# A change to a kernel

A Trainium2 kernel in raw Bass. Each change is traced through the code before it is run; then its result is given, and at the end why.

## The inputs

From the reference program:

~~~python
kernel_name = 'mk_conv_attn_hybrid_d2_conv_nchw96_f8f633'
~~~

The reference program's inputs, by name, type and shape:

~~~text
x: float32 [8, 96, 64, 64]
L0_conv_ln1_g: float32 [96]
L0_conv_ln1_b: float32 [96]
L0_conv_skip_scale: float32 [96]
L0_conv_ln2_g: float32 [96]
L0_conv_ln2_b: float32 [96]
L0_conv_skip_scale2: float32 [96]
L0_conv_in_proj_w: float32 [384, 96]
L0_conv_conv2d_w: float32 [192, 1, 3, 3]
L0_conv_conv2d_b: float32 [192]
L0_conv_x_proj_w: float32 [4, 38, 192]
L0_conv_dt_projs_w: float32 [4, 192, 6]
L0_conv_dt_projs_b: float32 [4, 192]
L0_conv_A_logs: float32 [768, 16]
L0_conv_Ds: float32 [768]
L0_conv_out_norm_g: float32 [192]
L0_conv_out_norm_b: float32 [192]
L0_conv_out_proj_w: float32 [96, 192]
L0_conv_cab_w1: float32 [32, 96, 3, 3]
L0_conv_cab_b1: float32 [32]
L0_conv_cab_w2: float32 [96, 32, 3, 3]
L0_conv_cab_b2: float32 [96]
L0_conv_ca_w1: float32 [3, 96, 1, 1]
L0_conv_ca_b1: float32 [3]
L0_conv_ca_w2: float32 [96, 3, 1, 1]
L0_conv_ca_b2: float32 [96]
L1_attn_Wqkv: float32 [96, 288]
L1_attn_bqkv: float32 [288]
L1_attn_Wff: float32 [96, 96]
L1_attn_bff: float32 [96]
L1_ffn_W1: float32 [384, 96]
L1_ffn_b1: float32 [384]
L1_ffn_W2: float32 [96, 384]
L1_ffn_b2: float32 [96]
~~~

## The kernel

This version passes the check below. Parts that the changes do not touch are left out, as marked.

~~~python
import concourse.bass as bass
import numpy as np
from concourse import mybir
from contextlib import ExitStack
F32 = mybir.dt.float32
BF16 = mybir.dt.bfloat16
F16 = mybir.dt.float16
F8 = mybir.dt.float8e5
ALU = mybir.AluOpType
ACT = mybir.ActivationFunctionType
AX_X = mybir.AxisListType.X
NB, C, H, W = 8, 96, 64, 64
L = H * W
DI = 2 * C
DA = 128
DR = DI - DA
NS = 16
# ... lines 18 to 21 left out
PIECE = DT0 + 2 * RANK
# ... lines 23 to 30 left out
CH = 512
NCH = L // CH
RPC = CH // W
SC = 1024
NSC = L // SC
PAD = W + 2
CRR = 16
# ... lines 38 to 43 left out
BRING = 2
# ... lines 45 to 47 left out
POOLED = (2, 5, 7, 10, 13, 15)
# ... lines 49 to 54 left out
def column_map():
    at, cols = 0, {}
# ... lines 57 to 63 left out
    ):
        cols[name] = (at, shape)
        at += int(np.prod(shape))
    return cols, at
def phase_columns():
    at, cols = 0, {}
    for name, shape in (("w_in", (512,)), ("w_x3", (NDIR, 3, XR3)), ("cab1", (3, C)), ("cab2", (3, C))):
        cols[name] = (at, shape)
        at += int(np.prod(shape))
    return cols, at
def setup_columns():
    at, cols = 0, {}
    for name, shape in (("conv_w", (9,)), ("a_log", (6, NS)), ("ds", (2, NDIR)), ("dt_w", (8, 128)), ("sel", (2, NS)), ("w1_t", (HID,)), ("w2_t", (MT, C))):
        cols[name] = (at, shape)
        at += int(np.prod(shape))
    return cols, at
def build(nc, x, weights, phase_weights, setup_weights, out, gate_dram, gn_dram):
    bc_dram = nc.dram_tensor("bc", (NDIR, 2, NS, L), F32, kind="Internal").ap()
    cols, n_cols = column_map()
# ... lines 83 to 86 left out
    def put(name, shape, dt):
        size = int(np.prod(shape[1:])) * (4 if dt == F32 else 2 if dt in (BF16, F16) else 1)
        t = nc.alloc_sbuf_tensor_at(name, shape, dt, offset=place[0])
        place[0] += (size + 31) // 32 * 32
        return t
    wt = put("wt", [128, n_cols], F32)
    conv_w = put("conv_w", [128, 9], F32)
    d_diag = put("d_diag", [128, 2, 128], F32)
# ... lines 95 to 100 stand in the diff
    b1_q8 = put("b1_q8", [128, MT], F8)
    b2_q8 = put("b2_q8", [C, 1], F8)
    b1_q = put("b1_q", [128, MT], F32)
    b2_q = put("b2_q", [C, 1], F32)
    carry = put("carry", [128, NS], F32)
# ... lines 106 to 115 left out
    def col(name, p=128, i=None):
        first, shape = cols[name]
        ap = wt[0:p, first:first + int(np.prod(shape))]
        if len(shape) == 2:
            ap = ap.rearrange("p (a b) -> p a b", a=shape[0])
        if len(shape) == 3:
            ap = ap.rearrange("p (a b c) -> p a b c", a=shape[0], b=shape[1])
        return ap if i is None else ap[:, i:i + 1]
    def phase_col(t, name, p=128):
        first, shape = pcols[name]
        first -= post_col if first >= post_col else x3_col if first >= x3_col else 0
        ap = t[0:p, first:first + int(np.prod(shape))]
# ... lines 128 to 132 left out
    def scol(t, name, p=128):
        first, shape = scols[name]
# ... lines 135 to 149 left out
    ua = big("ua", 0)
    ur = big("ur", KB16)
# ... lines 152 to 156 left out
    hi, mid, low = ([at(f"{n}{i}", [PIECE, L], BF16, o) for i, o in enumerate(where)]
                    for n, where in (("hi", (B1, 4 * KB16)), ("mid", (B1 + HALF, 4 * KB16 + HALF)),
                                     ("low", (C0 + 512 + 4096, 5 * KB16))))
    ya = big("ya", 4 * KB16)
    yr = big("yr", 5 * KB16)
    KB4 = SC * 4
    scan_place = iter(range(B0, B0 + 64 * KB4, KB4))
    def scan_buf(name, ring=None):
        first = [next(scan_place) for _ in range(ring or 1)][0]
# ... lines 166 to 169 left out
    yrc = big("yrc", 0, DR)
    sqa = big("sqa", KB16)
    sqr = big("sqr", 2 * KB16, DR)
    rs = big("rs", 3 * KB16)
    gate_a2 = big("gate_a2", B0)
    gate_r2 = big("gate_r2", B1, DR)
    gn_2 = big("gn_2", B2, C)
    x1 = big("x1", KB16, C)
    cen2 = big("cen2", 2 * KB16, C)
    sq2 = big("sq2", 3 * KB16, C)
    rs2 = big("rs2", 0, C)
# ... lines 181 to 187 left out
    x2 = x1
# ... lines 189 to 207 left out
    with ExitStack() as ctx:
        ps2 = [ctx.enter_context(nc.psum_tensor(f"ps{i}", [128, SC], F32)) for i in range(4)]
        ps = [[t[:, s * CH:(s + 1) * CH] for s in range(SLOTS)] for t in ps2]
        names = """w_loaded w_in_loaded post_w_loaded setup_act setup_dve setup_pool setup_d
        x_nat_in x_tok_in gn_stats gn_dve mean_mm gn_mm gn_act scales_ready x_turned gn_scaled gn_ready
        ln1_mean_mm ln1_centered ln1_squared ln1_var_mm ln1_log ln1_rsqrt ln1_unit ln1_ready pads_zero
        xi_mm xi_out xr_mm xr_out za_mm za_out zr_mm zr_out gn_stored gates_ready gates_stored
        conv_mm u_ready conv_r ur_ready xp_mm xp_hi xp_out xp_rest xp_mid xp_low
        parts_zero bc_stored parts_in
# ... lines 217 to 223 stand in the diff
        t1_mean_mm t1_centered t1_squared t1_var_mm t1_log t1_rsqrt tn_ready tn_one kv_mm kv_copied kvt_mm
        kvt_out m_mm m_out f_mm f_out attn_mm x3_ready
        t2_mean_mm t2_centered t2_squared t2_var_mm t2_log t2_rsqrt q1_ready h_mm h_half h_biased h_quant
        y_mm y_half y_biased y_ready stored""".split()
        S = {n: ctx.enter_context(nc.semaphore(n)) for n in names}
# ... lines 229 to 236 left out
        with nc.Block() as block:
            @block.sync
            def _(sp):
                sp.dma_start(wt[:, :], weights).then_inc(S["w_loaded"], 16)
# ... lines 241 to 245 left out
            def _(act):
                act.wait_ge(S["w_loaded"], 64 + 16 * GROUPS)
                nc.scalar.activation(a_neg[:, :, :], scol(setup, "a_log"), ACT.Exp).then_inc(S["setup_act"], 1)
            @block.vector
# ... lines 250 to 255 stand in the diff
                src = scol(setup, "dt_w", XR3)
                nc.vector.tensor_copy(dt_w[:, 0, :, :], src).then_inc(S["setup_dve"], 1)
                dve.wait_ge(S["setup_dve"], 1)
                nc.vector.tensor_tensor(dt_r[:, :, :], src, dt_w[:, 0, :, :], ALU.subtract).then_inc(S["setup_dve"], 1)
# ... lines 260 to 263 left out
                nc.vector.tensor_reduce(d_sum[:, :], scol(setup, "ds"), AX_X, ALU.add).then_inc(S["setup_d"], 1)
                dve.wait_ge(S["setup_d"], 1)
                for i in range(2):
                    nc.vector.tensor_scalar(d_diag[:, i, :], col("ident"), d_sum[:, i:i + 1], None, ALU.mult)
# ... lines 268 to 275 left out
                nc.vector.tensor_scalar(a_neg[:, :, :], a_neg[:, :, :], -1.0, None, ALU.mult)
                dve.wait_ge(S["setup_pool"], 1)
                w3 = phase_col(w_x3_sb, "w_x3")
                for g in range(2):
                    for order in range(2):
                        for i, src, lo_p, hi_p in ((order, order, 0, 128),
                                                   (2 + order, 2, DR * order, DR * order + DR)):
                            for to, st, first, count in ((NS * g, 2 * g, 3 * NS * order, NS),
                                                         (C_ROW + NS * g, 2 * g + 1, 3 * NS * order, NS),
                                                         (DT0 + RANK * g, 2 * g + order, 6 * NS, RANK)):
                                nc.vector.tensor_copy(w_xp[lo_p:hi_p, i, to:to + count],
                                                      w3[lo_p:hi_p, st, src, first:first + count])
# ... lines 288 to 293 left out
        def sl(j):
            return slice(j * CH, (j + 1) * CH) if isinstance(j, int) else bass.ds(j * CH, CH)
        def rows(j, by=0):
            return slice(j * RPC + by, j * RPC + by + RPC) if isinstance(j, int) else bass.ds(j * RPC + by, RPC)
        def rc(ap):
            return ap.rearrange("p (r w) -> p r w", w=W)
        def staggered(*stages):
            for t in range(NCH + max(lag for lag, _ in stages)):
                for lag, stage in sorted(stages, key=lambda s: -s[0]):
                    if 0 <= t - lag < NCH:
                        stage(t - lag)
        def wait_free(eng, freed, j, slots=1):
            if j >= slots:
                eng.wait_ge(freed, j - slots + 1)
        def ln_sum(pe, j, src, ready, bank, freed, done):
            pe.wait_ge(ready, j + 1)
            wait_free(pe, freed, j)
            pe.matmul(bank[0:C, :], col("ones_c", C), src[0:C, sl(j)], start=True, stop=True).then_inc(done, 1)
        def ln_center(dve, j, src, bank, mean_mm, cen, centered):
            dve.wait_ge(mean_mm, j + 1)
            dve.tensor_tensor(cen[:, sl(j)], src[0:C, sl(j)], bank[0:C, :], ALU.subtract).then_inc(centered, 1)
        def ln_square(act, j, cen, centered, sq, squared):
            act.wait_ge(centered, j + 1)
            act.activation(sq[:, sl(j)], cen[:, sl(j)], ACT.Square).then_inc(squared, 1)
        def ln_root(act, j, bank, var_mm, root, logged, done, p=C):
            act.wait_ge(var_mm, j + 1)
            act.activation(root[:, sl(j)], bank[0:p, :], ACT.Ln, bias=col("eps", p)).then_inc(logged, 1)
            act.wait_ge(logged, j + 1)
            act.activation(root[:, sl(j)], root[:, sl(j)], ACT.Exp, scale=-0.5).then_inc(done, 1)
        def ln_unit(dve, j, cen, root, rooted, unit, done):
            dve.wait_ge(rooted, j + 1)
            dve.tensor_tensor(unit[0:C, sl(j)], cen[:, sl(j)], root[:, sl(j)], ALU.mult).then_inc(done, 1)
        def prep_a(img):
            bank = dict(zip(("turn0", "turn1", "mean", "za", "var", "zr", "xi", "xr"), sum(ps, [])))
            with nc.Block() as block:
                @block.sync
                def _(sp):
                    sp.dma_start(w_in_sb[:, :], phase_weights[:, 0:x3_col]).then_inc(S["w_in_loaded"], 16)
                    sp.wait_ge(S["gn_ready"], NCH)
# ... lines 333 to 338 left out
                        pool.tensor_tensor(conv_diag[:, t, :], col("ident"), conv_w[:, t:t + 1].broadcast_to([128, 128]),
                                           ALU.mult)
                @block.scalar
                def _(act):
                    ln_exp_tables(act)
                    act.wait_ge(S["gn_mm"], 1)
                    act.activation(gn_small[:, 0:32], bank["xr"][0:C, 32:64], ACT.Ln,
                                   bias=col("eps", C)).then_inc(S["gn_act"], 1)
# ... lines 347 to 349 left out
                    def affine(j):
                        act.wait_ge(S["ln1_unit"], j + 1)
                        act.activation(cen1[:, sl(j)], cen1[:, sl(j)], ACT.Identity, bias=col("ln1", C, 1),
                                       scale=col("ln1", C, 0)).then_inc(S["ln1_ready"], 1)
                    def z_out(j):
                        act.wait_ge(S["za_mm"], j + 1)
                        act.copy(gate_a[:, sl(j)], bank["za"]).then_inc(S["za_out"], 1)
                        act.wait_ge(S["zr_mm"], j + 1)
                        act.copy(gate_r[:, sl(j)], bank["zr"][0:DR, :]).then_inc(S["zr_out"], 1)
# ... lines 359 to 363 left out
                def _(dve):
                    for j in range(NCH):
                        dve.bn_stats(rs1[:, 8 * j:8 * j + 6], x_nat[:, sl(j)]).then_inc(S["gn_stats"], 1)
                    dve.wait_ge(S["gn_stats"], NCH)
# ... lines 368 to 373 left out
                    dve.scalar_tensor_tensor(rs1[:, 67:68], rs1[:, 66:67], rs1[:, 66:67], rs1[:, 65:66],
                                             ALU.mult, ALU.add).then_inc(S["gn_dve"], 1)
# ... lines 376 to 379 left out
                    dve.scalar_tensor_tensor(gn_small[:, 32:64], bank["xr"][0:C, 0:32], -1.0, gn_small[:, 0:32],
                                             ALU.mult, ALU.mult).then_inc(S["scales_ready"], 1)
                    dve.wait_ge(S["scales_ready"], 1)
                    def normalise(j):
                        four = lambda ap: ap.rearrange("p (g t) -> p g t", g=4)
                        scale = gn_small[:, 4 * j:4 * j + 4].unsqueeze(2).broadcast_to([C, 4, 128])
# ... lines 386 to 405 left out
                def _(pe):
# ... lines 407 to 416 left out
                    def turn(j):
                        wait_free(pe, S["gn_scaled"], j, 2)
                        for q in range(4):
                            mm = pe.transpose(bank[f"turn{j % 2}"][0:C, q * 128:(q + 1) * 128], x_tok[:, 4 * j + q, :],
# ... lines 421 to 446 left out
        def prep_b():
            xp_bank = [ps[2 + i // SLOTS][i % SLOTS] for i in range(2 * SLOTS)]
            with nc.Block() as block:
# ... lines 450 to 484 left out
                def _(pe):
# ... lines 486 to 496 left out
                    for i in range(2 * NCH):
# ... lines 498 to 504 left out
                        else:
                            by_col = ua[:, :].rearrange("p (h w) -> p w h", w=W)[:, rows(j), :]
# ... lines 507 to 510 left out
                def _(act):
                    act.sem_inc(S["u_ready"], SLOTS)
                    with act.Fori(0, NCH // SLOTS) as pair_of:
# ... lines 514 to 523 left out
                        act.activation(ur[0:DR, part], conv_acc[0:DR, part], ACT.Silu,
                                       bias=col("conv_b", 128, 1)[0:DR, :])
                        turned = ur[DR:128, :].rearrange("p (w h) -> p h w", h=H)[:, bass.ds(pair_of * CRR, CRR), :]
                        act.activation(turned, rc(conv_acc[DR:128, part]), ACT.Silu,
                                       bias=col("conv_b", 128, 1)[DR:128, :]).then_inc(S["ur_ready"], 1)
                    def take(i):
# ... lines 530 to 535 left out
                        act.copy(xf, xp_bank[i % (2 * SLOTS)][0:XROWS, :]).then_inc(S["xp_out"], 1)
                    def middle(i):
                        o, j = divmod(i, NCH)
                        act.wait_ge(S["xp_rest"], i + 1)
                        act.copy(mid[o][:, sl(j)], rest[:, i % SLOTS, :]).then_inc(S["xp_mid"], 1)
# ... lines 541 to 546 left out
                def _(dve):
                    with dve.Fori(0, CONVR) as j:
                        acc = rc(conv_acc[:, bass.ds(j * CRC, CRC)])
                        for t in range(9):
                            tap = pad[1][:, bass.ds(j * CRR + t // 3, CRR), t % 3:t % 3 + W]
                            weight = col("conv_wr")[:, t:t + 1]
                            if t == 0:
                                dve.tensor_scalar(acc, tap, weight, None, ALU.mult).then_inc(S["conv_r"], 1)
# ... lines 555 to 576 left out
        def scan():
            pb, pc, py = ps2[0:2], ps2[2], ps2[3]
            def chunk_at(T, c):
                return c if T < 3 else NSC - 1 - c
            def span(first, n):
                return slice(first, first + n)
            def chunk(t, T, at):
                if T % 3 == 1:
                    return t[:, :].rearrange("p (h w) -> p w h", w=W)[:, span(at * (SC // H), SC // H), :]
                return t[:, span(at * SC, SC)]
            def like(t, T):
                return t.rearrange("p (w h) -> p w h", h=H) if T % 3 == 1 else t
# ... lines 589 to 602 left out
            with nc.Block() as block:
                @block.sync
                def _(sp):
                    def spread_row(T, at, kind, n, dst, landed):
                        if T % 3 < 2:
                            sp.dma_start(dst, bc_dram[2 * (T // 3) + kind, T % 3, n:n + 1, span(at * SC, SC)]
                                         .broadcast_to([128, SC])).then_inc(S[landed], 16)
                        else:
                            for h in range(2):
                                sp.dma_start(dst[DR * h:DR * h + DR, :],
                                             bc_dram[2 * (T // 3) + kind, h, n:n + 1, span(at * SC, SC)]
                                             .broadcast_to([DR, SC])).then_inc(S[landed], 16)
# ... lines 615 to 630 left out
                    def late(i):
                        if i < 4:
                            to_rows(sp, 1, 1, i // 2, i % 2).then_inc(S["bc_stored"], 16)
                        else:
                            p = (i - 4) // 4
                            which = to_parts if i % 2 == 0 else to_parts_dt
                            which(sp, 1, p, i // 2 % 2, (hi, mid, low)[p]).then_inc(S["parts_in"], 16)
# ... lines 638 to 644 left out
                def _(pe):
                    pe.sem_inc(S["summed"], CREDIT)
                    def spread(T, at, bank, n):
                        first = (0, 128, 64)[T % 3]
                        own = slice(0, 3 * NS) if T == 0 else slice(0, XR3)
                        for q in range(2):
                            mm = pe.matmul(bank[:, q * CH:(q + 1) * CH], sel[own, n, first:first + 128],
                                           part_cols(at, 2 * (T // 3), q, own), start=True, stop=True)
                        return mm
                    def pre_dt(T, at):
# ... lines 655 to 657 left out
                        for q in range(2):
                            for i, (k, w) in enumerate(ways):
                                for p in range(3):
                                    mm = pe.matmul(pc[:, q * CH:(q + 1) * CH], dt_w[own, p, w, :],
                                                   part_cols(at, k, q, own), start=(i == 0 and p == 0),
                                                   stop=(i == len(ways) - 1 and p == 2))
                        mm.then_inc(S["pre_mm"], 1)
                    def add_up(g, n):
                        if n == 0:
                            pe.wait_ge(S["y_taken"], g + CREDIT)
                        pe.wait_ge(S["weighted"], g * NS + n + 1 + CREDIT)
                        for q in range(2):
                            mm = pe.matmul(py[:, q * CH:(q + 1) * CH], col("ident"),
                                           state[:, slot(g, n), q * CH:(q + 1) * CH],
                                           start=(n == 0), stop=False)
                        mm.then_inc(S["summed"], 1)
# ... lines 674 to 683 stand in the diff
                                mm = pe.matmul(o, d_diag[:, T // 2, :] if T in (0, 2) else col("ident"),
                                               old[:, sl(2 * at + q)], start=False, stop=True)
                        return mm
                    def steps(T, c, previous, following):
                        g = c + T * NSC
                        at = chunk_at(T, c)
                        for n in range(NS):
# ... lines 691 to 693 left out
                            for m in SUMS_AT[n]:
                                if n >= OWN_FROM:
                                    add_up(g, m)
                                elif previous:
# ... lines 698 to 710 left out
                def _(act):
                    ln_exp_tables(act)
                    for q in ("carried", "y_taken"):
                        act.sem_inc(S[q], CREDIT)
                    def take_y(T, at, g):
                        if g == 0:
# ... lines 717 to 723 stand in the diff
                        act.copy(carry[:, n:n + 1], state[:, slot(g, n), last:last + 1]).then_inc(S["carried"], 1)
                    def softplus_abs(T, g):
                        bias = col("dt_b", 128, T)
                        act.wait_ge(S["pre_mm"], g + 1)
                        act.activation(zexp[:, :], pc[:, :], ACT.Abs, bias=bias).then_inc(S["dt_abs"], 1)
                    def softplus_relu(T, g):
                        act.activation(relu_v[:, :], pc[:, :], ACT.Relu, bias=col("dt_b", 128, T))\
                           .then_inc(S["dt_relu"], 1)
                    def softplus_exp(g):
                        act.wait_ge(S["dt_abs"], g + 1)
                        act.activation(zexp[:, :], zexp[:, :], ACT.Exp, scale=-1.0).then_inc(S["dt_exp"], 1)
                    def softplus_one(g):
                        act.wait_ge(S["dt_exp"], g + 1)
                        act.wait_ge(S["dt_relu"], g + 1)
                        act.activation(pc[:, :], zexp[:, :], ACT.Identity, bias=col("one")).then_inc(S["dt_one"], 1)
                    def softplus_ln(g):
                        act.wait_ge(S["dt_low"], g + 1)
                        act.activation(zexp[:, :], zexp[:, :], ACT.Ln, bias=col("one")).then_inc(S["dt_ln"], 1)
                    def delta_out(g):
                        act.wait_ge(S["du_ready"], g + 1)
                        act.wait_ge(S["decayed"], g * NS)
                        act.copy(delta[:, :], pc[:, :]).then_inc(S["delta_ready"], 1)
                    def steps(T, c, previous, following):
                        g = c + T * NSC
                        for n in range(NS):
# ... lines 749 to 751 left out
                            act.activation(pb[n % 2][:, :] if n in POOLED else decay[:, n % 2, :], delta[:, :], ACT.Exp,
                                           scale=a_neg[:, T, n:n + 1]).then_inc(S["decayed"], 1)
# ... lines 754 to 777 left out
                    act.copy(delta[:, :], pc[:, :]).then_inc(S["delta_ready"], 1)
# ... lines 779 to 782 left out
                def _(dve):
# ... lines 784 to 793 left out
                    def softplus_sum(g):
                        dve.wait_ge(S["dt_high"], g + 1)
                        dve.wait_ge(S["dt_ln"], g + 1)
                        dve.tensor_tensor(pc[:, :], zexp[:, :], pc[:, :], ALU.add).then_inc(S["delta_sum"], 1)
# ... lines 798 to 840 left out
                    dve.tensor_tensor(du[:, :], pc[:, :], u_of(0, 0), ALU.mult).then_inc(S["du_ready"], 1)
                    each_chunk(steps)
                @block.gpsimd
                def _(pool):
                    pool.sem_inc(S["weighted"], CREDIT)
                    pool.sem_inc(S["dbu_pooled"], CREDIT)
                    def times_b(T, c, i):
# ... lines 848 to 850 left out
                        last = POOLED[i - BRING] if i >= BRING else POOLED[i - BRING] - NS
                        pool.wait_ge(S["scanned"], g * NS + last + 1 + CREDIT)
                        pool.tensor_tensor(dbu[:, i % BRING, :], b_sb[:, i % BRING, :], du[:, :], ALU.mult)\
                            .then_inc(S["dbu_pooled"], 1)
                    def steps(T, c, previous, following):
                        g = c + T * NSC
                        for n in range(NS):
# ... lines 858 to 861 left out
                            pool.tensor_tensor(state[:, slot(g, n), :], state[:, slot(g, n), :], c_sb[:, n % CRING, :],
                                               ALU.mult).then_inc(S["weighted"], 1)
                    each_chunk(steps)
        def post_a(img):
            bank = dict(zip(("yr", "on_mean", "on_var", "out", "ln2_mean", "ln2_var", "cab1_0", "cab1_1"),
                            sum(ps, [])))
            with nc.Block() as block:
                @block.sync
                def _(sp):
                    sp.dma_start(gate_a2[:, :], gate_dram[0:DA, :]).then_inc(S["back_in"], 16)
                    sp.dma_start(gate_r2[:, :], gate_dram[DA:DI, :]).then_inc(S["back_in"], 16)
                    sp.dma_start(gn_2[:, :], gn_dram).then_inc(S["back_in"], 16)
                    sp.dma_start(post_w[:, :], phase_weights[:, post_col:n_pcols]).then_inc(S["post_w_loaded"], 16)
                    sp.wait_ge(S["x1_ready"], NCH)
# ... lines 876 to 894 stand in the diff
                        pe.matmul(bank["out"][0:C, :], col("w_out")[:, 0, :], ya[:, sl(j)], start=True, stop=False)
# ... lines 896 to 909 stand in the diff
                    def cab1(j):
                        pe.wait_ge(S["ln2_ready"], min(j + 2, NCH))
                        wait_free(pe, S["sides_out"], j, 2)
                        for t in range(3):
                            mm = pe.matmul(bank[f"cab1_{j % 2}"][0:C, :], phase_col(post_w, "cab1", C)[:, t, :],
                                           cpad[:, rows(j, t), :], start=(t == 0), stop=(t == 2))
                        mm.then_inc(S["cab1_mm"], 1)
# ... lines 917 to 922 left out
                    def cab2(j):
                        pe.wait_ge(S["gelu_out"], min(j + 2, NCH))
                        wait_free(pe, S["cb_out"], j, 2)
                        for t in range(3):
                            mm = pe.matmul(ps[0][j % 2][0:C, :], phase_col(post_w, "cab2", C)[:, t, :],
                                           hs[:, rows(j, t), :], start=(t == 0), stop=(t == 2))
                        mm.then_inc(S["cab2_mm"], 1)
                    staggered((0, cab1), (1, cab1_sum), (3, cab2))
                    pe.wait_ge(S["pooled"], NCH + 1)
# ... lines 932 to 937 left out
                def _(act):
                    ln_exp_tables(act)
                    def yr_copy(j):
                        act.wait_ge(S["yr_mm"], j + 1)
                        act.copy(yrc[:, sl(j)], bank["yr"][0:DR, :]).then_inc(S["yr_copied"], 1)
                    def on_square(j):
# ... lines 944 to 967 stand in the diff
                        for i in range(3):
                            dst, src = (slice(1, W), slice(0, W - 1)) if i == 0 else \
                                (slice(0, W), slice(0, W)) if i == 1 else (slice(0, W - 1), slice(1, W))
                            last = act.activation(hs[32 * i:32 * i + 32, rows(j, 1), dst],
                                                  rc(ps[2][j % 2][32 * i:32 * i + 32, :])[:, :, src],
                                                  ACT.Gelu, bias=col("cab1_b")[32 * i:32 * i + 32, :])
                        last.then_inc(S["gelu_out"], 1)
                    def cab2_out(j):
                        act.wait_ge(S["cab2_mm"], j + 1)
                        act.activation(cb[:, sl(j)], ps[0][j % 2][0:C, :], ACT.Identity,
                                       bias=col("cab2_b", C)).then_inc(S["cb_out"], 1)
                    staggered((1, gelu), (3, cab2_out))
                    act.wait_ge(S["ca1_mm"], 1)
                    act.activation(small[0:SQ3, 17:18], ps[1][0][0:SQ3, 0:1], ACT.Relu, bias=col("ca1_b", SQ3),
                                   scale=1.0 / L).then_inc(S["ca1_out"], 1)
                    act.wait_ge(S["ca2_mm"], 1)
                    act.activation(small[0:C, 18:19], ps[1][1][0:C, 0:1], ACT.Sigmoid,
# ... lines 985 to 990 stand in the diff
                    pool.memset(hs[:, :, :], 0.0).then_inc(S["hs_zero"], 1)
                @block.vector
                def _(dve):
# ... lines 994 to 1021 stand in the diff
                                                 ALU.mult, ALU.add).then_inc(S["x1_skipped"], 1)
                    dve.wait_ge(S["ln2_var_mm"], NCH)
                    side_rows = side[:, :].rearrange("p (r w) -> p r w", w=W)
                    dve.memset(side_rows[0:32, :, 0:1], 0.0).then_inc(S["side_zero"], 1)
                    dve.memset(side_rows[64:96, :, W - 1:W], 0.0).then_inc(S["side_zero"], 1)
                    def sides(j):
                        dve.wait_ge(S["cab1_mm"], j + 1)
                        for i in range(3):
                            dst, src = (slice(1, W), slice(0, W - 1)) if i == 0 else \
                                (slice(0, W), slice(0, W)) if i == 1 else (slice(0, W - 1), slice(1, W))
                            last = dve.tensor_copy(rc(side[32 * i:32 * i + 32, sl(j)])[:, :, dst],
                                                   rc(bank[f"cab1_{j % 2}"][32 * i:32 * i + 32, :])[:, :, src])
                        last.then_inc(S["sides_out"], 1)
                    def pool_sum(j):
                        dve.wait_ge(S["cb_out"], j + 1)
                        dve.tensor_reduce(small[0:C, 20 + j:21 + j], cb[:, sl(j)], AX_X, ALU.add)\
                           .then_inc(S["pooled"], 1)
                    staggered((0, sides), (4, pool_sum))
                    dve.wait_ge(S["pooled"], NCH)
                    dve.tensor_reduce(small[0:C, 16:17], small[0:C, 20:20 + NCH], AX_X, ALU.add)\
                       .then_inc(S["pooled"], 1)
        def post_b(img, b):
            bank = dict(zip(("t1_mean", "t1_var", "kv0", "kv1", "kvt", "m", "f"), sum(ps, [])))
            bank.update(zip(("attn", "t2_mean", "t2_var", "y", "h0", "h1", "h2"), sum(ps, [])))
            with nc.Block() as block:
# ... lines 1047 to 1057 left out
                def _(pe):
                    def kv_proj(j):
                        pe.wait_ge(S["tn_ready"], j + 1)
                        for i in (2 * j, 2 * j + 1):
                            wait_free(pe, S["kv_copied"], i, 2)
                            for q in range(2):
                                t = 2 * i + q
                                mm = pe.matmul(bank[f"kv{i % 2}"][:, q * 2 * C:(q + 1) * 2 * C],
                                               tn[:, t * 128:(t + 1) * 128], col("w_kv", C + 1),
                                               start=True, stop=True)
                            mm.then_inc(S["kv_mm"], 1)
                    def kv_sum(j):
                        pe.wait_ge(S["kv_copied"], 2 * j + 2)
                        for t in range(4 * j, 4 * j + 4):
                            mm = pe.matmul(bank["kvt"][0:C, 0:C], kv[:, t, C:2 * C], kv[:, t, 0:C],
                                           start=(t == 0), stop=(t == GROUPS - 1))
                        if j == NCH - 1:
                            mm.then_inc(S["kvt_mm"], 1)
# ... lines 1076 to 1098 left out
                    def back(j):
                        pe.wait_ge(S["h_quant"], j + 1)
                        wait_free(pe, S["y_half"], j)
                        for m in range(MT):
                            mm = pe.matmul(bank["y"][0:C, :], w2_q[:, m, :], h8[:, j % 2, m, :],
                                           start=(m == 0), stop=(m == MT - 1))
                        mm.then_inc(S["y_mm"], 1)
# ... lines 1106 to 1112 left out
                def _(act):
# ... lines 1114 to 1125 left out
                    act.copy(m_sb[:, :], bank["m"][0:C, 0:C]).then_inc(S["m_out"], 1)
                    def half(j):
                        if j >= 2:
                            act.wait_ge(S["h_biased"], j - 1)
                        for m in range(MT):
                            act.wait_ge(S["h_mm"], j * MT + m + 1)
                            act.copy(h16[:, j % 2, m, :], bank[f"h{m}"]).then_inc(S["h_half"], 1)
# ... lines 1133 to 1138 left out
                    def y_half(j):
# ... lines 1140 to 1142 left out
                        act.copy(y16[:, j % 2, :], bank["y"][0:C, :]).then_inc(S["y_half"], 1)
# ... lines 1144 to 1151 left out
                def _(dve):
                    def weigh(j):
                        if j == 0:
                            dve.wait_ge(S["ca_ready"], 1)
                            dve.wait_ge(S["x1_skipped"], NCH)
                        dve.scalar_tensor_tensor(x1[:, sl(j)], cb[:, sl(j)], small[0:C, 18:19], x1[:, sl(j)],
                                                 ALU.mult, ALU.add).then_inc(S["x2_ready"], 1)
# ... lines 1159 to 1178 left out
                    def bias_relu(j):
                        if j >= 2:
                            dve.wait_ge(S["h_quant"], j - 1)
                        for m in range(MT):
                            dve.wait_ge(S["h_half"], j * MT + m + 1)
                            last = dve.tensor_scalar(h16b[:, j % 2, m, :], h16[:, j % 2, m, :], b1_q[:, m:m + 1],
# ... lines 1185 to 1212 left out
    cols, n = column_map()
    scols, sn = setup_columns()
    pcols, pn = phase_columns()
    wt = _np.zeros((128, n), _np.float32)
    wp = _np.zeros((128, pn), _np.float32)
    ws = _np.zeros((128, sn), _np.float32)
    def put(name, value, p0=0):
        t, (first, shape) = (wt, cols[name]) if name in cols else (wp, pcols[name]) if name in pcols else \
            (ws, scols[name])
        value = _np.asarray(value)
        t[p0:p0 + value.shape[0], first:first + int(_np.prod(shape))] = value.reshape(value.shape[0], -1)
# ... lines 1224 to 1242 left out
        T, TR = 3 * (k // 2) + k % 2, 3 * (k // 2) + 2
# ... lines 1244 to 1262 left out
    on = _np.zeros((128, 2, 2), _np.float32)
# ... lines 1264 to 1295 left out
    row = _np.arange(XR3)
# ... lines 1297 to 1312 left out
    wt, wp, ws = pack(inputs)
# ... lines 1314 to 1321 left out
~~~

## The check

Each version is built for the chip and then run in the instruction-level simulator with its race detector on. The run must end, and the outputs must be finite and agree with the reference within bounds. A version can fail by a data race, a semaphore race, a deadlock, NaN or inf, wrong values, a read of memory that it has not written, or a refusal by the build. The simulator fills memory that was never written with NaN and refuses most reads of bytes that still belong to an earlier tile.

## Change 1, to the kernel above

~~~diff
--- before.py
+++ after.py
@@ -95,6 +95,7 @@
     sel = put("sel", [XR3, NS, 2 * 128], BF16)
     dt_w = put("dt_w", [XR3, 3, 8, 128], BF16)
     a_neg = put("a_neg", [128, 6, NS], F32)
+    fold_w = put("fold_w", [128, 128], F32)
     d_sum = put("d_sum", [128, 2], F32)
     w1_q = put("w1_q", [C, HID], F8)
     w2_q = put("w2_q", [128, MT, C], F8)
@@ -217,7 +218,7 @@
         pre_mm dt_abs dt_relu dt_exp dt_one dt_ln dt_low dt_high delta_sum delta_ready du_ready
         b_mm decayed dbu_ready dbu_pooled scanned carried weighted summed y_summed y_taken
         c_in_0 c_in_1 c_in_2 c_in_3 b_in_0 b_in_1
-        back_in yr_mm yr_copied on_mean_mm on_centered on_squared on_var_mm on_log on_rsqrt on_unit on_affine
+        back_in yr_mm yr_copied on_mean_mm on_centered on_squared sq_added on_var_mm on_log on_rsqrt on_unit
         gated out_mm x1_ready ln2_mean_mm ln2_centered ln2_squared ln2_var_mm ln2_log ln2_rsqrt ln2_unit
         cpad_zero side_zero ln2_ready hs_zero cab1_mm sides_out side_mm gelu_out cab2_mm cb_out pooled ca1_mm ca1_out ca2_mm ca_ready
         x_back x1_skipped x2_ready
@@ -250,6 +251,9 @@
             def _(dve):
                 dve.wait_ge(S["w_loaded"], 64 + 16 * GROUPS)
                 nc.vector.tensor_copy(conv_w[:, :], scol(setup, "conv_w"))
+                low, up = col("ident")[:, 0:DR], col("ident")[:, DR:128]
+                nc.vector.tensor_tensor(fold_w[:, 0:DR], low, up, ALU.add)
+                nc.vector.tensor_tensor(fold_w[:, DR:128], low, up, ALU.add)
                 for half in range(2):
                     nc.vector.tensor_copy(sel[:, :, half * 128:half * 128 + 128],
                                           scol(setup, "sel", XR3)[:, half, :].unsqueeze(2).broadcast_to([XR3, NS, 128]))
@@ -674,10 +678,14 @@
                         if n == NS - 1:
                             add_y(g // NSC, chunk_at(g // NSC, g % NSC)).then_inc(S["y_summed"], 1)
                     def add_y(T, at):
-                        old = (ua, None, ur, ya, None, yr)[T]
+                        old = (ua, None, ur, ya, None, None)[T]
                         for q in range(2):
                             o = py[:, q * CH:(q + 1) * CH]
-                            if T % 3 == 1:
+                            if T == 5:
+                                by_col = yr[DR:128, :].rearrange("p (h w) -> p w h", w=W)[:, rows(2 * at + q), :]
+                                pe.matmul(o, col("ident", DR), yr[0:DR, sl(2 * at + q)], start=False, stop=False)
+                                mm = pe.matmul(rc(o), col("ident")[DR:128, :], by_col, start=False, stop=True)
+                            elif T % 3 == 1:
                                 by_col = ya[:, :].rearrange("p (h w) -> p w h", w=W)[:, rows(2 * at + q), :]
                                 mm = pe.matmul(rc(o), col("ident"), by_col, start=False, stop=True)
                             else:
@@ -717,7 +725,14 @@
                             act.wait_ge(S["parts_in"], 24 * 16)
                             act.wait_ge(S["bc_stored"], 12 * 16)
                         act.wait_ge(S["y_summed"], g + 1)
-                        act.copy(chunk(yr if T % 3 == 2 else ya, T, at), like(py[:, :], T)).then_inc(S["y_taken"], 1)
+                        if T % 3 == 2:
+                            by_col = yr[DR:128, :].rearrange("p (h w) -> p w h", w=W)
+                            act.copy(yr[0:DR, span(at * SC, SC)], py[0:DR, :])
+                            last = act.copy(by_col[:, span(at * (SC // H), SC // H), :],
+                                            py[DR:128, :].rearrange("p (w h) -> p w h", h=H))
+                        else:
+                            last = act.copy(chunk(ya, T, at), like(py[:, :], T))
+                        last.then_inc(S["y_taken"], 1)
                     def carry_on(T, g, n):
                         last = SC - 1 if T < 3 else 0
                         act.wait_ge(S["scanned"], g * NS + n + 1 + CREDIT)
@@ -876,19 +891,18 @@
                     sp.dma_start(x_nat2[:, :], img(xv)).then_inc(S["x_back"], 16)
                 @block.tensor
                 def _(pe):
-                    first = cols["ident"][0] + DR
-                    hi_ = wt[:, first:first + 128]
                     def fold(j):
-                        turned = yr[:, :].rearrange("p (w h) -> p h w", h=H)[:, rows(j), :]
-                        wait_free(pe, S["yr_copied"], j)
-                        pe.matmul(bank["yr"], col("ident"), yr[:, sl(j)], start=True, stop=False)
-                        pe.matmul(rc(bank["yr"]), hi_, turned, start=False, stop=True).then_inc(S["yr_mm"], 1)
-                    def sum_192(j, a, r, name, ready, freed, done):
-                        pe.wait_ge(ready, j + 1)
-                        wait_free(pe, freed, j)
-                        pe.matmul(bank[name], col("ones_di"), a[:, sl(j)], start=True, stop=False)
-                        pe.matmul(bank[name], col("ones_di", DR), r[:, sl(j)],
-                                  start=False, stop=True).then_inc(done, 1)
+                        wait_free(pe, S["on_centered"], j)
+                        pe.matmul(bank["yr"], fold_w[:, :], yr[:, sl(j)], start=True, stop=True)\
+                          .then_inc(S["yr_mm"], 1)
+                        pe.matmul(bank["on_mean"], col("ones_di"), ya[:, sl(j)], start=True, stop=False)
+                        pe.matmul(bank["on_mean"], col("ones_di"), yr[:, sl(j)], start=False, stop=True)\
+                          .then_inc(S["on_mean_mm"], 1)
+                    def var_192(j):
+                        pe.wait_ge(S["sq_added"], j + 1)
+                        wait_free(pe, S["on_log"], j)
+                        pe.matmul(bank["on_var"], col("ones_di"), sqa[:, sl(j)], start=True, stop=True)\
+                          .then_inc(S["on_var_mm"], 1)
                     def out_proj(j):
                         pe.wait_ge(S["gated"], j + 1)
                         wait_free(pe, S["x1_ready"], j)
@@ -896,14 +910,11 @@
                         pe.matmul(bank["out"][0:C, :], col("w_out", DR)[:, 1, :], yrc[:, sl(j)],
                                   start=False, stop=True).then_inc(S["out_mm"], 1)
                     staggered((0, fold),
-                              (1, lambda j: sum_192(j, ya, yrc, "on_mean", S["yr_copied"], S["on_centered"],
-                                                    S["on_mean_mm"])),
-                              (2, lambda j: sum_192(j, sqa, sqr, "on_var", S["on_squared"], S["on_log"],
-                                                    S["on_var_mm"])),
-                              (4, out_proj),
-                              (5, lambda j: ln_sum(pe, j, x1, S["x1_ready"], bank["ln2_mean"], S["ln2_centered"],
+                              (1, var_192),
+                              (3, out_proj),
+                              (4, lambda j: ln_sum(pe, j, x1, S["x1_ready"], bank["ln2_mean"], S["ln2_centered"],
                                                    S["ln2_mean_mm"])),
-                              (6, lambda j: ln_sum(pe, j, sq2, S["ln2_squared"], bank["ln2_var"], S["ln2_log"],
+                              (5, lambda j: ln_sum(pe, j, sq2, S["ln2_squared"], bank["ln2_var"], S["ln2_log"],
                                                    S["ln2_var_mm"])))
                     pe.wait_ge(S["post_w_loaded"], 16)
                     pe.wait_ge(S["cpad_zero"], 2)
@@ -944,24 +955,17 @@
                         act.wait_ge(S["on_centered"], j + 1)
                         act.activation(sqa[:, sl(j)], ya[:, sl(j)], ACT.Square)
                         act.activation(sqr[:, sl(j)], yrc[:, sl(j)], ACT.Square).then_inc(S["on_squared"], 1)
-                    def on_affine(j):
-                        act.wait_ge(S["on_unit"], j + 1)
-                        act.activation(ya[:, sl(j)], ya[:, sl(j)], ACT.Identity, bias=col("on")[:, 0, 1:2],
-                                       scale=col("on")[:, 0, 0:1])
-                        act.activation(yrc[:, sl(j)], yrc[:, sl(j)], ACT.Identity, bias=col("on", DR)[:, 1, 1:2],
-                                       scale=col("on", DR)[:, 1, 0:1]).then_inc(S["on_affine"], 1)
                     def ln2_affine(j):
                         act.wait_ge(S["ln2_unit"], j + 1)
                         act.activation(cpad[:, rows(j, 1), :], rc(cen2[:, sl(j)]), ACT.Identity,
                                        bias=col("ln2", C, 1), scale=col("ln2", C, 0)).then_inc(S["ln2_ready"], 1)
-                    staggered((0, yr_copy), (1, on_square),
-                              (2, lambda j: ln_root(act, j, bank["on_var"], S["on_var_mm"], rs, S["on_log"],
+                    staggered((0, yr_copy), (0, on_square),
+                              (1, lambda j: ln_root(act, j, bank["on_var"], S["on_var_mm"], rs, S["on_log"],
                                                     S["on_rsqrt"], 128)),
-                              (3, on_affine),
-                              (5, lambda j: ln_square(act, j, cen2, S["ln2_centered"], sq2, S["ln2_squared"])),
-                              (6, lambda j: ln_root(act, j, bank["ln2_var"], S["ln2_var_mm"], rs2, S["ln2_log"],
+                              (4, lambda j: ln_square(act, j, cen2, S["ln2_centered"], sq2, S["ln2_squared"])),
+                              (5, lambda j: ln_root(act, j, bank["ln2_var"], S["ln2_var_mm"], rs2, S["ln2_log"],
                                                     S["ln2_rsqrt"])),
-                              (7, ln2_affine))
+                              (6, ln2_affine))
                     act.wait_ge(S["hs_zero"], 1)
                     def gelu(j):
                         act.wait_ge(S["side_mm"], j + 1)
@@ -985,6 +989,10 @@
                                    bias=col("ca2_b", C)).then_inc(S["ca_ready"], 1)
                 @block.gpsimd
                 def _(pool):
+                    for j in range(NCH):
+                        pool.wait_ge(S["on_squared"], j + 1)
+                        pool.tensor_tensor(sqa[0:DR, sl(j)], sqa[0:DR, sl(j)], sqr[:, sl(j)], ALU.add)\
+                            .then_inc(S["sq_added"], 1)
                     pool.wait_ge(S["gated"], NCH)
                     pool.memset(cpad[:, 0:1, :], 0.0).then_inc(S["cpad_zero"], 1)
                     pool.memset(cpad[:, H + 1:H + 2, :], 0.0).then_inc(S["cpad_zero"], 1)
@@ -994,28 +1002,32 @@
                     def on_center(j):
                         dve.wait_ge(S["on_mean_mm"], j + 1)
                         dve.tensor_tensor(ya[:, sl(j)], ya[:, sl(j)], bank["on_mean"], ALU.subtract)
+                        dve.wait_ge(S["yr_copied"], j + 1)
                         dve.tensor_tensor(yrc[:, sl(j)], yrc[:, sl(j)], bank["on_mean"][0:DR, :], ALU.subtract)\
                            .then_inc(S["on_centered"], 1)
                     def on_unit(j):
                         dve.wait_ge(S["on_rsqrt"], j + 1)
-                        dve.tensor_tensor(ya[:, sl(j)], ya[:, sl(j)], rs[:, sl(j)], ALU.mult)
-                        dve.tensor_tensor(yrc[:, sl(j)], yrc[:, sl(j)], rs[0:DR, sl(j)], ALU.mult)\
-                           .then_inc(S["on_unit"], 1)
+                        dve.scalar_tensor_tensor(ya[:, sl(j)], ya[:, sl(j)], col("on")[:, 0, 0:1], rs[:, sl(j)],
+                                                 ALU.mult, ALU.mult).then_inc(S["on_unit"], 1)
+                        dve.scalar_tensor_tensor(yrc[:, sl(j)], yrc[:, sl(j)], col("on", DR)[:, 1, 0:1],
+                                                 rs[0:DR, sl(j)], ALU.mult, ALU.mult).then_inc(S["on_unit"], 1)
                     def gate(j):
                         if j == 0:
                             dve.wait_ge(S["back_in"], 48)
-                        dve.wait_ge(S["on_affine"], j + 1)
-                        dve.tensor_tensor(ya[:, sl(j)], ya[:, sl(j)], gate_a2[:, sl(j)], ALU.mult)
-                        dve.tensor_tensor(yrc[:, sl(j)], yrc[:, sl(j)], gate_r2[:, sl(j)], ALU.mult)\
-                           .then_inc(S["gated"], 1)
+                        dve.wait_ge(S["on_unit"], 2 * j + 1)
+                        dve.scalar_tensor_tensor(ya[:, sl(j)], ya[:, sl(j)], col("on")[:, 0, 1:2], gate_a2[:, sl(j)],
+                                                 ALU.add, ALU.mult)
+                        dve.wait_ge(S["on_unit"], 2 * j + 2)
+                        dve.scalar_tensor_tensor(yrc[:, sl(j)], yrc[:, sl(j)], col("on", DR)[:, 1, 1:2],
+                                                 gate_r2[:, sl(j)], ALU.add, ALU.mult).then_inc(S["gated"], 1)
                     def skip(j):
                         dve.wait_ge(S["out_mm"], j + 1)
                         dve.scalar_tensor_tensor(x1[:, sl(j)], gn_2[:, sl(j)], col("skip", C), bank["out"][0:C, :],
                                                  ALU.mult, ALU.add).then_inc(S["x1_ready"], 1)
-                    staggered((1, on_center), (3, on_unit), (3, gate), (4, skip),
-                              (5, lambda j: ln_center(dve, j, x1, bank["ln2_mean"], S["ln2_mean_mm"], cen2,
+                    staggered((0, on_center), (2, on_unit), (2, gate), (3, skip),
+                              (4, lambda j: ln_center(dve, j, x1, bank["ln2_mean"], S["ln2_mean_mm"], cen2,
                                                       S["ln2_centered"])),
-                              (7, lambda j: ln_unit(dve, j, cen2, rs2, S["ln2_rsqrt"], cen2, S["ln2_unit"])))
+                              (6, lambda j: ln_unit(dve, j, cen2, rs2, S["ln2_rsqrt"], cen2, S["ln2_unit"])))
                     dve.wait_ge(S["x_back"], 16)
                     with dve.Fori(0, NCH) as j:
                         dve.scalar_tensor_tensor(x1[:, sl(j)], x1[:, sl(j)], col("skip2", C), x_nat2[:, sl(j)],
~~~

### Trace

1. Hunks in order.
- `fold_w` [128,128] F32 is added: 512 bytes per partition in the `put` area.
- Semaphore `on_affine` leaves and `sq_added` comes; the count is unchanged.
- Setup DVE writes `fold_w` from two slices of `ident`.
- `add_y` at T == 5 uses two K=64 matmuls into a `py` bank, the second with a by-column view of `yr[DR:128]`.
- `take_y` at T = 2, 5 splits into two ACT copies, the upper half stored turned.
- post_a PE: `fold` and the mean merge, `var_192` is new, and lags shrink by one.
- post_a ACT: `on_affine` goes and lags change.
- post_a Pool: adds `sqr` into `sqa[0:DR]`.
- post_a DVE: `on_unit` and `gate` become `scalar_tensor_tensor`, `on_unit` counts two per j, and lags shrink.

2. `fold_w`: who writes it before PE reads? The lines `tensor_tensor(fold_w[:, 0:DR], low, up, ALU.add)` and its twin fill columns 0..63 and 64..127, so all bytes are covered. They follow the `w_loaded` wait that covers `ident`. The reader sits several blocks later. Local `low` shadows the outer list only inside this function. Both inputs start at partition 0, in one quadrant. The space total cannot be formed, because the lines that set the big offsets are left out. Growth is 512 bytes.

3. Does `fold_w` compute the fold? As lhsT, fold_w[k,m] = ident[k,m] + ident[k,64+m] for m < 64, which is one at k = m and k = m+64. Output row m is therefore yr[m] + yr[m+64]. The old form did the same with a turned view of the upper half. The new form needs the upper half of `yr` already in row order.

4. `take_y` layout. For at = 0, `py[DR:128]` as "p (w h) -> p w h" is [64,16,64]. The target "p (h w) -> p w h" sliced `span(0, 16)` is [64,16,64]. Scan element w*64+h lands at h*64+w. For at = 1, w runs 16..31, and for at = 3, 48..63. The four chunks tile all 64 columns. The lower half is plain. Both copies start at legal partitions 0 and 64, and in and out start together.

5. `y_taken` is only on the second copy; is the first covered? The Trainium skill, in its PSUM page, gives ScalarE a strict FIFO queue, and a single queue carries both copies. The printed code uses the same pairing for `sqa` then `sqr.then_inc(S["on_squared"])`. The first copy touches py rows 0..63 and the second rows 64..127, so there is no overlap between them.

6. `add_y`, T = 5, g = 20, at = 3, q = 0: `rows(6)` is w 48..55, giving [64,8,64], matching `rc(o)` [128,8,64]. The first matmul has lhsT `ident[0:64, 0:128]`, which puts yr[0:64] on output rows 0..63 and adds zero elsewhere. The second has `ident[64:128, :]`, filling rows 64..127. With q = 1, w is 56..63. For g = 23, at = 0 reads w 0..15. The chunk reads exactly what T = 2 wrote and what `take_y` of the same g will overwrite, after `y_summed`. The T = 2 copies are ordered by the `y_taken` wait in `add_up` (g+CREDIT). `start=False` follows the `start=True` of n == 0 over all 128 rows of that bank, so the bits are set. T = 2 still takes `ur` with `d_diag`, and T = 1, 4 the `ya` branch.

7. Are the two K=64 matmuls safe together? They sit on rows 0..63 and 64..127 of the array, which are different row tiles, and both write the same bank in all quadrants. The PSUM page of the Trainium skill says such writes from different row tiles into one bank and quadrant can collide. Nothing waits between them. MATMULs start and complete in program order, so an order exists on the queue, but the page says software must keep row tiles apart. On silicon this is a real exposure. Whether the race detector models row tiles inside TensorE is not shown; both accesses come from one in-order queue, which is the ordering a detector between engines would take. This stays open as the main risk.

8. `yr` storage shares bytes with `low[1]` at 5*KB16. `take_y` at g == 0 waits `parts_in` 24*16 and `bc_stored` 12*16 before any ya or yr write, and T = 2 comes later. That closes it.

9. post_a banks. `fold(j)` waits `on_centered` >= j. DVE raises it after `wait_ge(S["yr_copied"], j + 1)` and after reading `on_mean`, so both banks are free. For j = 0 there is no wait, for j = 1 one, for j = 7 seven. The mean is ones_di over 128 rows of `yr`; summing both halves equals summing the folded 64 rows.

10. Squares. ACT writes sqa[:, sl(j)] and sqr, Pool waits `on_squared` j+1, adds rows 0..63 in SBUF only, and raises `sq_added`. PE waits `sq_added` j+1. Rows 64..127 are ordered through Pool. The bank is freed by `on_log` >= j, after the Ln has read it. The variance sum equals the old two-matmul sum.

11. Aliases: x1 sits on sqa, cen2 on sqr, sq2 on rs, rs2 on yrc. x1[sl(j)] is written after out_mm j, which follows gated, on_rsqrt and on_var_mm of j. cen2[j] follows Pool's read through the same chain. sq2[j] follows `ln2_centered` j, behind DVE's `on_unit` reads. rs2[j] follows ln2_var_mm j, after out_proj read yrc. Where `cpad` lies is left out; its lag behind gate remains four trips (2 to 6 against 3 to 7).

12. Deadlock, trip t = 0: PE fold(0), ACT yr_copy(0), DVE on_center(0), ACT on_square(0), Pool add 0. t = 1: PE var(0), fold(1) needing on_centered 1; ACT ln_root(0), then yr_copy(1). t = 2: DVE on_unit(0) needs on_rsqrt 1 from ACT t = 1. t = 3: PE out_proj(0) needs gated 1 from DVE t = 2; skip(0) follows. Middle t = 6: PE var2(1) needs ACT's ln_square(1) of t = 5; DVE ln_unit(0) needs ACT t = 5. Last: PE ends at t = 12 with var2(7), ACT ln_root(7) follows at 12, DVE unit(7) and ACT affine(7) at 13. Each wait looks to an earlier trip or an earlier place, so no cycle forms.

13. DVE arithmetic: (ya*scale)*rs, then (ya+bias)*gate equals the removed Identity affine and product. `on_unit` is 2j+1 after ya and 2j+2 after yrc; gate waits those values in that order. j = 7 gives 15 and 16. All increments come from DVE, so none is mixed. Pointer scalars are [P,1] in SBUF at partition 0. Pool's later `gated` NCH wait comes after its loop, which needs only `on_squared`, so it does not block.

14. Weighing: values, counts and aliases close. The riskiest new access is the T = 5 pair of K=64 matmuls into one `py` bank, closed for the simulator only by TensorE's program order; a row-tile check would make it a bank conflict. Unseen space totals are a smaller risk. The forecast is a pass.

Verdict before the run: it passes the check (chance of passing: 70 in 100).

### Result

The version failed with a data race.

~~~text
PsumBankConflict: PSUM bank conflict (core 0): PE WRITE(ps3) and the earlier PE WRITE(ps3) both use PSUM bank 6, partitions 0-31, and nothing orders them: the earlier instruction is PE instruction #1508 and engine PE is only synchronized with PE instructions through #1483. PSUM collision: two Tensor Engine matmuls from different row tiles (stationary operands at SBUF partitions 0 and 64, tiling mode 64x128) write the same PSUM bank quadrant (partitions 0-127 and 0-127) without ordering. The PE array runs different row tiles of one tiling mode concurrently; on trn2 this is NRT error 1004 (PSUM_COLLISION) at 4 or more fp32 columns per matmul and silently wrong sums at 1-2 columns.
Prior Instruction I-4493 :  PE Matmult out=[dt.float32@ps3_set:[[1024, 128], [1, 512]]] in=[dt.float32@yr_93_set+3072:[[4096, 64], [1, 512]], dt.float32@wt_49_set+807:[[1483, 64], [1, 128]]] start_tensor_calc=False stop_tensor_calc=False tile_size=(64, 128) tile_position=(0, 0) 
Current Instruction I-4494 :  PE Matmult out=[dt.float32@ps3_set:[[1024, 128], [1, 512]]] in=[dt.float32@yr_93_set+262192:[[4096, 64], [1, 8], [64, 64]], dt.float32@wt_49_set+95719:[[1483, 64], [1, 128]]] start_tensor_calc=False stop_tensor_calc=True tile_size=(64, 128) tile_position=(64, 0) 
~~~

## Trying a fix

Step 7 found this: #1508 and its successor are the T == 5 pair into ps3, bank 6, stationary rows at partitions 0 and 64. Splitting the output into rows 0..63 and 64..127 keeps all 128 contraction rows, hence one row tile and disjoint quadrants, without another table.

~~~diff
--- before.py
+++ after.py
@@ -683,7 +683,9 @@
                             o = py[:, q * CH:(q + 1) * CH]
                             if T == 5:
-                                by_col = yr[DR:128, :].rearrange("p (h w) -> p w h", w=W)[:, rows(2 * at + q), :]
-                                pe.matmul(o, col("ident", DR), yr[0:DR, sl(2 * at + q)], start=False, stop=False)
-                                mm = pe.matmul(rc(o), col("ident")[DR:128, :], by_col, start=False, stop=True)
+                                by_col = yr[:, :].rearrange("p (h w) -> p w h", w=W)[:, rows(2 * at + q), :]
+                                pe.matmul(o[0:DR, :], col("ident")[:, 0:DR], yr[:, sl(2 * at + q)],
+                                          start=False, stop=True)
+                                mm = pe.matmul(rc(o[DR:128, :]), col("ident")[:, DR:128], by_col,
+                                               start=False, stop=True)
                             elif T % 3 == 1:
                                 by_col = ya[:, :].rearrange("p (h w) -> p w h", w=W)[:, rows(2 * at + q), :]
~~~

Both matmuls now share one row tile and write disjoint quadrants. Each also reads the other half of yr, weighted by zero: T = 2 filled it with finite values, and the y_taken wait for g + CREDIT keeps every earlier T = 5 copy finished. Each half closes its accumulation with stop=True. Remaining risks are the handling of that split group and faults in post_a that the run never reached. Chance of passing: 80 in 100.

The patched version passed the check.

The pass confirms that the checker accepts two full-height matmuls writing separate output halves, each closed with `stop=True`; it was not run on a chip. The patch cures the fault: a single row tile is left and the quadrants are disjoint, with no wait added. The turned storage of the upper half and the post_a changes stay. Each matmul now also reads the 64 rows that its stationary operand weights by zero. No other printed line of the change needs the same mend.

## Why change 1 failed

The PSUM page that step 7 names gives the rule: matmuls from different row tiles of one tiling mode may not write one bank and quadrant at the same time, and software must keep them apart. Before the change, T == 5 issued a single full-height matmul per `q`, with `col("ident")` over all of `yr`, so there was no second row tile.

A chip would be harmed too: the page measured error 1004 at 4 or more fp32 columns, and these matmuls have 512. This kernel itself was not run on one.

The trace in hindsight. Step 7 went wrong, and step 14 carried it into the forecast. Step 7 found the pair, the bank and the page's warning, then left it open because both writes come "from one in-order queue, which is the ordering a detector between engines would take". That guess about the checker had no source. The TensorE page of the Trainium skill has row tiles start about 4 ns apart and run concurrently while completing in order, so completion order does not keep them apart in time. The slices `yr[0:DR` and `yr[DR:128`, with N = 512 each, were enough to decide it. Step 14 repeated the mistake with "closed for the simulator only by TensorE's program order".

Step 5 partly rests on the pairing already used for `sqa` and `sqr`. The message raises nothing there, and the patched version keeps it.

To carry over. When matmuls of one tiling mode take SBUF operands from different row tiles, such as 64-row operands that start at partitions 0 and 64, check whether they write the same PSUM bank and quadrant, whether or not they belong to one accumulation. If they do, TensorE program order does not make them safe.
